# Conditional low-rank linear layers and token mixing with per-sample experts

A Trainium2 kernel in raw Bass, and a series of changes to it. Each change is traced through the code, then its result is given.

The kernel treats 64 samples of 64 by 512 as 32 pairs, one sample per partition half, and works through them in 8 quads of four pairs. For each quad the tensor engine multiplies the selected token matrices (`w2_sel`, `w3_now`; for quad 1 `w2_next`, `w3_next`) into `y_ps`, the scalar engine copies the product to `p_now`, and `mix` multiplies the rows of `x_raw` by it into the four banks of `y_ps`. The vector engine copies the result to `y_all`, high and low parts go to `yy`, and `apply` multiplies them by `g01` into `o_ps`, while `reduce` and `add_v` add the low-rank term through `z` and `v_sel`. The sync engine loads `x` and stores the output, and the GPSIMD engine gathers expert rows and places `u_sel`. Each engine runs its own stream, written out or, as partly in the sync and tensor engines, in `Fori` loops, and hand-placed semaphores such as `x_in`, `p_set`, `y_done`, `yf_set` and `o_done` order them.

## The inputs

The reference program's inputs, by name, type and shape:

~~~text
x: float32 [64, 64, 512]
itok_B_0_3: int32 [64]
itok_B_0_6: int32 [64]
itok_B_0_7: int32 [64]
itok_B_1_198: int32 [64]
L0_cond_W_base: float32 [512, 512]
L0_cond_Wt: float32 [512, 512]
L0_cond_A: float32 [4, 16, 512]
L0_cond_B_w: float32 [4, 512, 16]
L0_cond_Wp: float32 [512, 512]
L0_cond_scaling: float32 [4]
L1_cond_W: float32 [512, 512]
L1_cond_A: float32 [8, 16, 512]
L1_cond_Bm: float32 [8, 512, 16]
L1_cond_scalings: float32 [8]
L2_cond_weights: float32 [8, 64, 64]
L3_cond_weights: float32 [200, 64, 64]
~~~

## The kernel

This version passes the check below. Parts that the changes do not touch are left out, as marked.

~~~python
from contextlib import ExitStack
import concourse.bass as bass
from concourse import mybir
ALU = mybir.AluOpType
ACT = mybir.ActivationFunctionType
F32 = mybir.dt.float32
F32R = mybir.dt.float32r
I32 = mybir.dt.int32
PART = 128
BATCH = 64
SEQ = 64
D = 512
RANK = 16
E0 = 4
E1 = 8
E2 = 8
E3 = 200
KC = D // PART
PAIRS = BATCH * SEQ // PART
QUAD = 4
QUADS = PAIRS // QUAD
W3_FIRST = 12
W3_TURN = 4
R0 = E0 * RANK
R1 = E1 * RANK
EF = E0 * E1
ZR = 4 * RANK
W2J = E2 * SEQ // PART
def wait(eng, sem, value):
    if not isinstance(value, int) or value > 0:
        eng.wait_ge(sem, value)
def build(nc, x, e0_ids, e1_ids, e2_ids, e3_ids, w_base, w_t, a0, b0, w_p, s0, w1, a1, b1, s1, w2, w3, out):
    ctx = ExitStack()
    with ctx:
        def sb(name, shape, dt=F32, of=ctx):
            return of.enter_context(nc.sbuf_tensor(name, shape, dt))
        def sem(name):
            return ctx.enter_context(nc.semaphore(name))
        v_table = nc.dram_tensor("v_table", [EF * RANK + R1, D], F32, kind="Internal").ap()
# ... lines 40 to 97 left out
        v_tab = sb("v_tab", [PART, E1 // 2, D])
        u_tab = sb("u_tab", [PART, KC, E0 + E1, RANK])
        w2T = sb("w2T", [PART, E2, SEQ])
        w3_all = sb("w3_all", [PART, PAIRS, SEQ])
        p_now = sb("p_now", [PART, QUAD, SEQ])
        w2_sel = sb("w2_sel", [PART, QUAD, SEQ])
        w3_now = sb("w3_now", [PART, QUAD, SEQ])
        w2_next = sb("w2_next", [PART, QUAD, SEQ])
        w3_next = sb("w3_next", [PART, QUAD, SEQ])
        x_raw = sb("x_raw", [PART, QUAD, D])
        z = sb("z", [PART, 2, SEQ])
        y_ps = ctx.enter_context(nc.psum_tensor("y_ps", [PART, QUAD, D], F32))
        o_ps = [ctx.enter_context(nc.psum_tensor(f"o_ps{n}", [PART, D], F32)) for n in range(QUAD)]
        bank = [y_ps[:, 0, :], y_ps[:, 1, :], y_ps[:, 2, :], o_ps[2][:, :],
                o_ps[0][:, :], o_ps[1][:, :], y_ps[:, 3, :], o_ps[3][:, :]]
        ones_set = sem("ones_set")
        ident_set = sem("ident_set")
        ident2_set = sem("ident2_set")
        ids_in, ids_f_set = sem("ids_in"), sem("ids_f_set")
# ... lines 117 to 127 left out
        w3_plus = sem("w3_plus")
        setup_ps = sem("setup_ps")
        setup_act = sem("setup_act")
        setup_dve = sem("setup_dve")
        table_out = sem("table_out")
        iota_set, code_step, code_set, rows_set = sem("iota_set"), sem("code_step"), sem("code_set"), sem("rows_set")
        v_rows_set = sem("v_rows_set")
        w2_placed = sem("w2_placed")
        p_done, p_set = sem("p_done"), sem("p_set")
        x_in = [sem(f"x_in{h}") for h in range(2)]
        y_done, yh_set, yl_set = sem("y_done"), sem("yh_set"), sem("yl_set")
        yf_set = sem("yf_set")
        u_placed = sem("u_placed")
        z_done, z_set = sem("z_done"), sem("z_set")
        v_in = sem("v_in")
        v_done = sem("v_done")
        o_done, o_set, o_set_dve = sem("o_done"), sem("o_set"), sem("o_set_dve")
        o_out = [sem(f"o_out{h}") for h in range(2)]
        x_rows = x.rearrange("(n b) s d -> n (b s) d", b=2).rearrange("n p d -> p n d")
        out_rows = out.rearrange("(n b) s d -> n (b s) d", b=2).rearrange("n p d -> p n d")
        w3_flat = w3.rearrange("e c d -> (e c) d")
        ORDER = {"g1_0": 0, "g1_0d": 2, "g1_1": 1, "g1_2": 2, "g1_3": 6, "wpT_0": 0, "wpT_1": 1, "wpT_2": 2, "wpT_3": 6,
# ... lines 150 to 152 left out
        ACT_STEPS = ["g1_0", "g1_0d", "g1_1", "wb_high_1", "g1_2", "g1_3", "wpT_0", "wb_high_2", "wpT_2", "a1T", "wb_high_3",
                     "vu", "v0T", "gu1T", "v1", "vuT", "gu1", "v0g1", "v0g1_both",
                     "g01_0", "g01_1", "g01_2", "g01_3"]
        DVE_STEPS = ["wb_high_0", "wb_high_0d", "wb_low_0", "g1_0", "g1_0d", "g1_1", "wb_low_1", "g1_2", "g1_3",
                     "wpT_1", "wb_low_2", "wpT_3", "a0T", "a1T", "w2T_0", "w2T", "wb_low_3",
                     "vuT", "cross_lows", "cross", "cross_even", "cross_odd", "v0g1",
                     "v_2", "v_1", "v_3", "v_0",
                     "g01_0", "g01_1", "g01_2", "g01_3"]
        ACT_DONE = {name: n + 1 for n, name in enumerate(ACT_STEPS)}
        DVE_DONE = {name: n + 1 for n, name in enumerate(DVE_STEPS)}
        place = {name: n for n, name in enumerate(ORDER)}
        def y_of(u):
            at = D // 2 * (u % 2)
            return y_ps[:, u // 2 * 2:u // 2 * 2 + 2, at:at + D // 2].rearrange("p b (k t) -> p b k t", k=KC)
        p_bank = y_ps[:, 1, 0:QUAD * SEQ]
        last_halves = (o_ps[QUAD - 1][:, 0:D // 2], y_ps[:, 2, 0:D // 2])
        def y_count(i, u):
            return u + 1 if isinstance(i, int) and i == 0 else QUAD * i + (u + 2) % QUAD + 1
        def z_rows(u, b):
            at = SEQ // 2 * (2 * (u % 2) + (b + u // 2) % 2)
            return slice(at, at + SEQ // 2)
        def bank_of(name):
            return bank[ORDER[name]]
        block = ctx.enter_context(nc.Block())
        @block.sync
        def _(sp):
# ... lines 179 to 181 left out
            def load_wb(k):
                sp.dma_start(wb_sb[:, k, :], wb_rows[:, k, :]).then_inc(wb_in[k], 16)
# ... lines 184 to 191 left out
            sp.dma_start(a0_sb[:, :], a0.rearrange("e r d -> (e r) d")).then_inc(a0_in, 16)
            sp.dma_start(w2_sb[:, :, :], w2.rearrange("e (a j) d -> (e a) j d", j=W2J)).then_inc(w2_in, 16)
            sp.dma_start(s0_sb[:, :], s0.partition_broadcast(PART)).then_inc(b0_in, 16)
            sp.dma_start(b0_sb[:, :, :, :], b0.rearrange("e (p s) r -> p e s r", s=KC)).then_inc(b0_in, 16)
            sp.dma_start(wt_sb[:, :, :], w_t.rearrange("(c p) d -> p c d", p=PART)).then_inc(wt_in, 16)
            load_wb(3)
            sp.dma_start(s1_sb[:, :], s1.partition_broadcast(PART)).then_inc(b1_in, 16)
            sp.dma_start(b1_sb[:, :, :, :], b1.rearrange("e (p s) r -> p e s r", s=KC)).then_inc(b1_in, 16)
            def load(i, h):
                if isinstance(i, int) and i < 2:
                    wait(sp, y_done, 2 * i * (h + 1))
                else:
                    wait(sp, y_done, QUAD * (i - 1) + QUAD - 2 * h)
                sp.dma_start(x_raw[:, 2 * h:2 * h + 2, :],
                             x_rows[:, bass.ds(QUAD * i + 2 * h, 2), :]).then_inc(x_in[h], 16)
            def store_last(u):
                if u % 2 == 1 and u < QUAD - 1:
                    sp.wait_ge(o_set_dve, 2 * (QUADS - 1) + 1)
                else:
                    sp.wait_ge(o_set, 2 * (QUADS - 1) + (u + 1) // 2 + 1)
                sp.dma_start(out_rows[:, PAIRS - QUAD + u, :], o_sb[:, u, :]).then_inc(o_out[u // 2], 16)
            def store(i, h):
                sp.wait_ge(o_set, 2 * i + h + 1)
                sp.wait_ge(o_set_dve, 2 * i + h + 1)
                sp.dma_start(out_rows[:, bass.ds(QUAD * i + 2 * h, 2), :],
                             o_sb[:, 2 * h:2 * h + 2, :]).then_inc(o_out[h], 16)
            for h in range(2):
                load(0, h)
            sp.wait_ge(setup_act, ACT_DONE["v1"])
            sp.dma_start(v_table[EF * RANK:, :], v1[:, :]).then_inc(table_out, 16)
            load(1, 0)
            for g in (2, 1, 3, 0):
                sp.wait_ge(setup_dve, DVE_DONE[f"v_{g}"])
                sp.dma_start(v_table[PART * g:PART * g + PART, :], v_tab[:, g, :]).then_inc(table_out, 16)
            load(1, 1)
            sp.wait_ge(v_in, 32)
            for h in (1, 0):
                load(2, h)
            store(0, 0)
            def turn(i, more=True):
                store(i - 1, 1)
                if more:
                    for h in (1, 0):
                        load(i + 2, h)
                store(i, 0)
            with sp.Fori(1, QUADS - 2) as i:
                turn(i)
            turn(QUADS - 2, more=False)
            store(QUADS - 2, 1)
            for u in range(QUAD - 1):
                store_last(u)
            for half in range(2):
                if half == 0:
                    sp.wait_ge(o_set_dve, 2 * QUADS)
                else:
                    sp.wait_ge(o_set, 2 * QUADS + 1)
                to = slice(D // 2 * half, D // 2 * half + D // 2)
                sp.dma_start(out_rows[:, PAIRS - 1, to], o_sb[:, QUAD - 1, to]).then_inc(o_out[1], 16)
            for h in range(2):
                sp.wait_ge(o_out[h], 16 * (QUADS - 1) + 32 + 16 * h)
        @block.gpsimd
        def _(pool):
# ... lines 254 to 264 left out
            def gather_w3(pairs):
                for j in pairs:
                    pool.indirect_dma_start(
                        out=w3_all[:, j, :], out_offset=None, in_=w3_flat,
                        in_offset=bass.IndirectOffsetOnAxis(ap=w3_rows[:, j:j + 1], axis=0)
                    ).then_inc(w3_in[min(j // QUAD, 2)] if j < W3_FIRST else w3_more, 16)
            def fetch_v(i):
                wait(pool, v_done, 2 * QUAD * i)
                for h in range(2):
                    pool.indirect_dma_start(
                        out=v_sel[:, h, :], out_offset=None, in_=v_table,
                        in_offset=bass.IndirectOffsetOnAxis(ap=v_rows[:, h, i:i + 1], axis=0)
                    ).then_inc(v_in, 16)
            def place_u(i, h):
                code = pool.value_load(ef_code2[0:1, bass.ds(QUAD // 2 * i + h, 1)], min_val=0, max_val=(E0 * E1) ** 4 - 1)
                for u in range(2):
                    for b in range(2):
                        at = 5 * (2 * u + b)
                        for part, e in ((0, (code >> at) & (E0 - 1)), (1, ((code >> (at + 2)) & (E1 - 1)) + E0)):
                            nc.gpsimd.tensor_copy(
                                u_sel[2 * h + u][:, :, b, RANK * part:RANK * part + RANK],
                                u_tab[:, :, bass.ds(e, 1), :].rearrange("p k a r -> p k (a r)")
                            ).then_inc(u_placed, 1)
            def plus_wb(k):
                pool.wait_ge(wb_in[k], 16)
                blk = wb_sb[:, k, PART * k:PART * k + PART]
                nc.gpsimd.tensor_tensor(blk, blk, ident[:, :], ALU.add).then_inc(wb_plus, 1)
            for k in range(KC):
                pool.wait_ge(w1_in[k], 16)
                blk = w1_sb[:, k, k, :]
                nc.gpsimd.tensor_tensor(blk, blk, ident[:, :], ALU.add).then_inc(w1_plus, 1)
                if k < 2:
                    plus_wb(k)
            pool.wait_ge(rows_set, 1)
            gather_w3(range(0, 1))
            plus_wb(2)
            gather_w3(range(1, 5))
            plus_wb(3)
            gather_w3(range(5, W3_FIRST - 1))
            pool.wait_ge(code_set, 1)
            pool.wait_ge(setup_act, ACT_DONE["gu1"])
            for h in range(2):
                place_u(0, h)
            gather_w3(range(W3_FIRST - 1, W3_FIRST))
            def gather_turn(i):
                first = W3_FIRST + W3_TURN * i
                if first < PAIRS:
                    wait(pool, w3_more, 16 * W3_TURN * i)
                    gather_w3(range(first, first + W3_TURN))
            pool.wait_ge(z_done, 1)
            place_u(1, 0)
            pool.wait_ge(y_done, QUAD)
            pool.wait_ge(table_out, 16 * (1 + E1 // 2))
            pool.wait_ge(v_rows_set, 4)
            fetch_v(0)
            pool.wait_ge(z_done, 2)
            place_u(1, 1)
            pool.wait_ge(y_done, 2 * QUAD)
            gather_turn(0)
            fetch_v(1)
            for i in range(1, QUADS - 1):
                pool.wait_ge(z_done, i + 2)
                place_u(i + 1, 0)
                fetch_v(i + 1)
# ... lines 329 to 331 left out
        def _(act):
            for n, t in enumerate((e0_ids, e1_ids, e2_ids, e3_ids)):
                act.dma_start(ids_row[:, n, :], t.partition_broadcast(1)).then_inc(ids_in, 16)
            def read(name, dst, src):
                act.wait_ge(setup_ps, place[name] + 1)
                nc.scalar.activation(dst, src, ACT.Copy).then_inc(setup_act, 1)
            def high(dst, src):
                nc.scalar.activation(dst, src, ACT.Copy).then_inc(setup_act, 1)
            def high_wb(k):
                act.wait_ge(wb_plus, k + 1)
                high(wb[:, 0, k, :], wb_sb[:, k, :])
            def read_g1(k):
                read(f"g1_{k}", g1[:, 0, k, :], bank_of(f"g1_{k}"))
# ... lines 345 to 363 left out
            read("gu1", u_tab[:, :, E0:, :].rearrange("p k f r -> p k (f r)"),
                 bank_of("gu1").rearrange("p (k r) -> p k r", k=KC))
            def high_y(i, u):
                act.wait_ge(yf_set, y_count(i, u))
                wait(act, o_done, QUAD * (i - 1) + u + 1)
                nc.scalar.activation(yy[u][:, :, 0, :], y_all[u][:, :, :], ACT.Copy).then_inc(yh_set, 1)
            def copy_p(i):
                act.wait_ge(p_done, 2 * QUAD * (i + 1))
                wait(act, y_done, QUAD * i)
                nc.scalar.activation(p_now[:, :, :], p_bank.rearrange("p (n d) -> p n d", d=SEQ),
                                     ACT.Copy).then_inc(p_set, 1)
            def copy_half_z(h):
                act.wait_ge(z_done, h + 1)
                nc.scalar.activation(z[:, h, :], y_ps[:, 0, SEQ * h:SEQ * h + SEQ], ACT.Copy).then_inc(z_set, 1)
            def copy_z(i, bank):
                act.wait_ge(z_done, i + 2)
                act.wait_ge(v_done, 2 * QUAD * i)
                nc.scalar.activation(z[:, :, :], bank[:, 0:2 * SEQ].rearrange("p (h t) -> p h t", h=2),
                                     ACT.Copy).then_inc(z_set, 1)
            def copy_out(i, u, by=None):
                if by is None:
                    act.wait_ge(o_done, QUAD * i + u + 1)
                else:
                    act.wait_ge(v_done, by)
                wait(act, o_out[u // 2], 16 * i)
                nc.scalar.activation(o_sb[:, u, :], o_ps[u][:, :], ACT.Copy).then_inc(o_set, 1)
            def turn(i, more=True):
                if more:
                    copy_p(i + 1)
                high_y(i, 3)
                copy_z(i, o_ps[0] if more else y_ps[:, 0, :])
                if more:
                    high_y(i + 1, 0)
                    copy_out(i, 0)
                    high_y(i + 1, 1)
                    copy_out(i, 2)
                    high_y(i + 1, 2)
# ... lines 401 to 404 left out
            def read_g01(k):
                read(f"g01_{k}", g01[:, 0, k, :], bank_of(f"g01_{k}"))
# ... lines 407 to 426 left out
            copy_out(QUADS - 1, 2)
            act.wait_ge(o_done, PAIRS + 1)
            act.wait_ge(o_out[1], 16 * (QUADS - 1))
            nc.scalar.activation(o_sb[:, QUAD - 1, D // 2:], last_halves[1], ACT.Copy).then_inc(o_set, 1)
        @block.vector
        def _(dve):
            def link(ins):
                steps[0] += 1
                ins.then_inc(code_step, 1)
                dve.wait_ge(code_step, steps[0])
            steps = [0]
            def find_w3_rows():
                dve.wait_ge(iota_set, 1)
                for b in range(2):
                    half = slice(SEQ * b, SEQ * b + SEQ)
                    link(nc.vector.tensor_scalar(lane64[half, :], lane[half, :], float(-SEQ * b), None, ALU.add))
                    last = nc.vector.scalar_tensor_tensor(
                        out=w3_rows[half, :], in0=ids[half, 3, :].rearrange("p (j b) -> p b j", b=2)[:, b],
                        scalar=float(SEQ), in1=lane64[half, :], op0=ALU.mult, op1=ALU.add)
                    if b == 0:
                        link(last)
                last.then_inc(rows_set, 1)
            def find_row_shift():
                dve.wait_ge(iota_set, 1)
                even = owner[:, :].rearrange("p (j two) -> p two j", two=2)[:, 0]
                link(nc.vector.tensor_tensor(is_e2[:, :], even[:, 0:2], even[:, 2:4], ALU.add))
                link(nc.vector.tensor_tensor(is_e[:, :], is_e2[:, 0:1], is_e2[:, 1:2], ALU.add))
                for g in range(4):
                    rows = slice(2 * RANK * g, 2 * RANK * g + 2 * RANK)
                    link(nc.vector.scalar_tensor_tensor(
                        out=row_shift[rows, :], in0=is_e[rows, :], scalar=float(RANK - EF * RANK), in1=lane[rows, 0:1],
                        op0=ALU.mult, op1=ALU.add))
                    link(nc.vector.tensor_scalar(row_shift[rows, :], row_shift[rows, :],
                                                 float(EF * RANK - RANK - 2 * RANK * g), None, ALU.add))
            def find_v_rows():
# ... lines 462 to 467 left out
                for g in range(4):
# ... lines 469 to 471 left out
                    nc.vector.scalar_tensor_tensor(
                        out=v_rows[rows, :, :], in0=pick, scalar=float(RANK),
                        in1=row_shift[rows, :].unsqueeze(2).to_broadcast([2 * RANK, 2, QUADS]),
                        op0=ALU.mult, op1=ALU.add).then_inc(v_rows_set, 1)
            def scale(n, b_in, b_sb, b_by, s_sb):
                dve.wait_ge(b_in, 32)
                nc.vector.tensor_tensor(b_by[:, :, :, :].rearrange("p s e r -> p e s r"), b_sb[:, :, :, :],
                                        s_sb[:, :].unsqueeze(2).unsqueeze(3).to_broadcast([PART, n, KC, RANK]),
                                        ALU.mult).then_inc(b_scaled, 1)
            def read(name, dst, src, in1, op):
                dve.wait_ge(setup_ps, place[name] + 1)
                nc.vector.tensor_tensor(dst, src, in1, op).then_inc(setup_dve, 1)
            def low(dst, src, high, ready):
                dve.wait_ge(setup_act, ACT_DONE[ready])
                nc.vector.tensor_tensor(dst, src, high.bitcast(F32), ALU.subtract).then_inc(setup_dve, 1)
            def read_low(name, dst, src, high):
                dve.wait_ge(setup_act, ACT_DONE[name])
                read(name, dst, src, high.bitcast(F32), ALU.subtract)
            def low_wb(k):
                if k == 0:
                    dve.wait_ge(setup_dve, DVE_DONE["wb_high_0d"])
                    nc.vector.tensor_tensor(wb[:, 1, 0, :], wb_sb[:, 0, :], wb[:, 0, 0, :].bitcast(F32),
                                            ALU.subtract).then_inc(setup_dve, 1)
                else:
                    low(wb[:, 1, k, :], wb_sb[:, k, :], wb[:, 0, k, :], f"wb_high_{k}")
            def low_g1(k):
                read_low(f"g1_{k}", g1[:, 1, k, :], bank_of(f"g1_{k}"), g1[:, 0, k, :])
# ... lines 499 to 501 left out
            for b in range(2):
                half = slice(SEQ * b, SEQ * b + SEQ)
                nc.vector.tensor_copy(ident2[half, :], ident[half, half]).then_inc(ident2_set, 1)
            find_row_shift()
            dve.wait_ge(wb_in[0], 16)
# ... lines 507 to 516 left out
            dve.wait_ge(ids_spread, 1)
            nc.vector.tensor_copy(ids[:, :, :].rearrange("p n b -> p (n b)"), y_ps[:, 3, 0:4 * BATCH]).then_inc(ids_set, 1)
            dve.wait_ge(ids_set, 1)
            find_w3_rows()
# ... lines 521 to 539 left out
            def copy(name, dst, src):
                dve.wait_ge(setup_ps, place[name] + 1)
                nc.vector.tensor_copy(dst, src).then_inc(setup_dve, 1)
# ... lines 543 to 554 left out
            def copy_y(i, u):
                dve.wait_ge(y_done, QUAD * i + (QUAD if (u >= 2) == (isinstance(i, int) and i == 0) else 2))
                wait(dve, z_done, u // 2 + 1 if isinstance(i, int) and i == 1 else i + 1 if not isinstance(i, int) or i > 1 else 0)
                wait(dve, yl_set, QUAD * (i - 1) + u + 1)
                nc.vector.tensor_copy(y_all[u][:, :, :].rearrange("p k (b t) -> p b k t", b=2),
                                      y_of(u)).then_inc(yf_set, 1)
            def low_y(i, u):
                dve.wait_ge(yh_set, QUAD * i + u + 1)
                wait(dve, o_done, QUAD * (i - 1) + u + 1)
                nc.vector.tensor_tensor(yy[u][:, :, 1, :], y_all[u][:, :, :],
                                        yy[u][:, :, 0, :].bitcast(F32), ALU.subtract).then_inc(yl_set, 1)
            def add_w3(i, to=w3_now):
                if isinstance(i, int) and i < 3:
                    dve.wait_ge(w3_in[i], 16 * QUAD if i < 2 else 16 * (W3_FIRST - 2 * QUAD))
                else:
                    dve.wait_ge(w3_more, 16 * W3_TURN * (i - 2))
                if to is w3_now:
                    wait(dve, p_done, 2 * QUAD * i)
                nc.vector.tensor_tensor(to[:, :, :], w3_all[:, bass.ds(QUAD * i, QUAD), :], ident2[:, :].unsqueeze(1).to_broadcast([PART, QUAD, SEQ]),
                                        ALU.add).then_inc(w3_plus, 1)
            def load_g(i):
                return dve.value_load(g_code[0:1, bass.ds(i, 1)], min_val=0, max_val=E2 ** (2 * QUAD) - 1)
            def place_w2(i, to=w2_sel, code=None, pairs=range(QUAD)):
                if to is w2_sel:
                    wait(dve, p_done, 2 * QUAD * i)
                if code is None:
                    code = load_g(i)
                for u in pairs:
                    for b in range(2):
                        g = (code >> (3 * (2 * u + b))) & (E2 - 1)
                        rows = slice(SEQ * b, SEQ * b + SEQ)
                        nc.vector.tensor_copy(to[rows, u, :],
                                              w2T[rows, bass.ds(g, 1), :].rearrange("p a c -> p (a c)")
                                              ).then_inc(w2_placed, 1)
            def copy_out(i, u, by=None):
                if by is None:
                    dve.wait_ge(o_done, QUAD * i + u + 1)
                else:
                    dve.wait_ge(v_done, by)
                wait(dve, o_out[u // 2], 16 * i)
                nc.vector.tensor_copy(o_sb[:, u, :], o_ps[u][:, :]).then_inc(o_set_dve, 1)
            def turn(i, ahead=True, more=True):
                copy_out(i - 1, 3)
                low_y(i, 3)
                if more:
                    for u in (2, 3, 0, 1):
                        copy_y(i + 1, u)
                if ahead:
                    place_w2(i + 2)
                    add_w3(i + 2)
                if more:
                    low_y(i + 1, 0)
                    copy_out(i, 1)
                    low_y(i + 1, 1)
                    low_y(i + 1, 2)
# ... lines 610 to 623 left out
            read("cross", cross_sum[:, :], bank_of("cross")[:, 0:R0], cross_sum[:, :], ALU.add)
            dve.wait_ge(setup_dve, DVE_DONE["cross"])
            nc.vector.tensor_tensor(cross[:, 0, :], cross_sum[:, :], is_e[:, :].to_broadcast([PART, R0]),
                                    ALU.mult).then_inc(setup_dve, 1)
            dve.wait_ge(setup_dve, DVE_DONE["cross_even"])
            nc.vector.tensor_tensor(cross[:, 1, :], cross_sum[:, :], cross[:, 0, :],
# ... lines 630 to 640 left out
            def low_g01(t):
                read_low(f"g01_{t}", g01[:, 1, t, :], bank_of(f"g01_{t}"), g01[:, 0, t, :])
# ... lines 643 to 661 left out
            copy_out(QUADS - 1, 1)
            dve.wait_ge(o_done, PAIRS)
            dve.wait_ge(o_out[1], 16 * (QUADS - 1))
            nc.vector.tensor_copy(o_sb[:, QUAD - 1, 0:D // 2], last_halves[0]).then_inc(o_set_dve, 1)
        @block.tensor
        def _(pe):
            def free_bank(name):
                last = None
                for before in list(ORDER)[:place[name]]:
                    if ORDER[before] == ORDER[name]:
                        last = before
                if last in ACT_DONE:
                    pe.wait_ge(setup_act, ACT_DONE[last])
                if last in DVE_DONE:
                    pe.wait_ge(setup_dve, DVE_DONE[last])
            def mm(dst, lhsT, rhs, start, stop):
                return nc.tensor.matmul(dst, lhsT, rhs, start=start, stop=stop)
            def gu1T_part(chunks):
                for k in chunks:
                    for a, b in ((0, 0), (0, 1), (1, 0)):
                        last = mm(bank_of("gu1T"), a1T[:, a, k, :], wb[:, b, k, :],
                                  k == 0 and a == b == 0, k == KC - 1 and a == 1)
                return last
            def flip(name, src, chunks, rows=PART):
                for k in range(chunks):
                    last = nc.tensor.transpose(bank_of(name)[:, rows * k:rows * k + rows],
                                               src[:, PART * k:PART * k + PART], ident[0:rows, 0:rows])
                last.then_inc(setup_ps, 1)
            def g01_part(k, t, parts):
                for a, b in parts:
                    last = mm(bank_of(f"g01_{t}"), wb[:, a, k, PART * t:PART * t + PART], g1[:, b, k, :],
                              k == 0 and a == b == 0, k == KC - 1 and a == 1)
                return last
            def g01_high():
                pe.wait_ge(setup_act, ACT_DONE["g1_0d"])
                pe.wait_ge(setup_dve, DVE_DONE["wb_high_0"])
                for t in (1, 2, 3, 0):
                    if t == 0:
                        pe.wait_ge(setup_dve, DVE_DONE["wb_high_0d"])
                    g01_part(0, t, ((0, 0),))
            def g01_step(k, blocks=range(KC)):
                pe.wait_ge(setup_dve, max(DVE_DONE["g1_0d" if k == 0 else f"g1_{k}"], DVE_DONE[f"wb_low_{k}"]))
                for t in blocks:
                    last = g01_part(k, t, ((0, 1), (1, 0)) if k == 0 else ((0, 0), (0, 1), (1, 0)))
                    if k == KC - 1:
                        last.then_inc(setup_ps, 1)
            def keep_warm(count):
                for _ in range(count):
                    nc.tensor.transpose(o_ps[3][:, 0:PART], ident[:, :], ident[:, :])
            pe.wait_ge(ident_set, 1)
            keep_warm(9)
            def flip_w1(k):
                pe.wait_ge(w1_plus, k + 1)
                for c in range(KC):
                    last = nc.tensor.transpose(bank_of(f"g1_{k}")[:, PART * c:PART * c + PART],
                                               w1_sb[:, k, c, :], ident[:, :])
                last.then_inc(setup_ps, 1)
# ... lines 719 to 729 left out
            mm(y_ps[:, 3, 0:4 * BATCH], ones_row[:, :], ids_f[:, :, :].rearrange("p n b -> p (n b)"),
               True, True).then_inc(ids_spread, 1)
            flip_w1(2)
            g01_step(1)
# ... lines 734 to 789 left out
            pe.wait_ge(setup_act, ACT_DONE["gu1T"])
            flip("gu1", gu1T, KC)
            def token_ready(i):
                pe.wait_ge(w2_placed, 2 * QUAD * (i + 1))
                pe.wait_ge(w3_plus, i + 1)
            def token_mix(i):
                w2_of, w3_of = (w2_next, w3_next) if isinstance(i, int) and i == 1 else (w2_sel, w3_now)
                for u in range(QUAD):
                    for b in range(2):
                        rows = slice(SEQ * b, SEQ * b + SEQ)
                        mm(p_bank[rows, SEQ * u:SEQ * u + SEQ], w2_of[rows, u, :], w3_of[rows, u, :],
                           True, True).then_inc(p_done, 1)
            def mix_ready(i, h):
                pe.wait_ge(x_in[h], 16 * (i + 1))
                pe.wait_ge(p_set, i + 1)
            def mix(h):
                for u in range(2 * h, 2 * h + 2):
                    for k in range(KC):
                        for half in range(2):
                            to = slice(SEQ * half, SEQ * half + SEQ)
                            col = D // 2 * (u % 2) + SEQ * k
                            d = PART * k + SEQ * half
                            for b in range(2):
                                rows = slice(SEQ * b, SEQ * b + SEQ)
                                last = mm(y_ps[to, 2 * h + b, col:col + SEQ], x_raw[rows, u, d:d + SEQ], p_now[rows, u, :],
                                          True, True)
                    last.then_inc(y_done, 1)
            def apply(i, u, first=False, behind_v=False, ready=None):
                pe.wait_ge(yl_set, QUAD * i + u + 1)
                for k in range(KC):
                    if first:
                        pe.wait_ge(setup_dve, DVE_DONE[f"g01_{k}"])
                    mm(o_ps[u][:, :], yy[u][:, k, 0, :], g01[:, 0, k, :], k == 0 and not behind_v, False)
                    mm(o_ps[u][:, :], yy[u][:, k, 0, :], g01[:, 1, k, :], False, False)
                    if k == KC - 1 and ready is not None:
                        ready()
                    last = mm(o_ps[u][:, :], yy[u][:, k, 1, :], g01[:, 0, k, :], False, behind_v and k == KC - 1)
                last.then_inc(o_done, 1)
            def v_ready(i):
                pe.wait_ge(z_set, i + 2)
                pe.wait_ge(v_in, 16 * 2 * (i + 1))
                wait(pe, o_set, 2 * i)
                wait(pe, o_set_dve, 2 * i)
            def add_v(opened, whole=QUAD):
                for u in range(QUAD):
                    for b in range(2):
                        rows, to = z_rows(u, b), slice(SEQ * b, SEQ * b + SEQ)
                        if u >= whole:
                            mm(last_halves[0][to, :], z[rows, u // 2, :], v_sel[rows, u // 2, 0:D // 2], True, False)
                            mm(last_halves[1][to, :], z[rows, u // 2, :], v_sel[rows, u // 2, D // 2:], True, False).then_inc(v_done, 1)
                            continue
                        mm(o_ps[u][to, :], z[rows, u // 2, :], v_sel[rows, u // 2, :],
                           u >= opened, u < opened).then_inc(v_done, 1)
            def place_ready(i):
                pe.wait_ge(u_placed, 4 * QUAD * (i + 1))
            def next_ready(i):
                pe.wait_ge(yf_set, QUAD * i + QUAD)
                token_ready(i + 1)
            def reduce(bank, h, ready=None):
                for k in range(KC):
                    if k == KC - 1 and ready is not None:
                        ready()
                    for u in range(2 * h, 2 * h + 2):
                        for b in range(2):
                            done = mm(bank[z_rows(u, b), SEQ * h:SEQ * h + SEQ], u_sel[u][:, k, b, :],
                                      y_all[u][:, k, SEQ * b:SEQ * b + SEQ], k == 0, k == KC - 1)
                return done
            def burst(i):
                token_mix(i + 1)
                place_ready(i)
                for h in range(2):
                    pe.wait_ge(x_in[h], 16 * (i + 2))
                pe.wait_ge(o_set, 2 * i - 1)
                reduce(o_ps[0], 0)
                reduce(o_ps[0], 1, lambda: pe.wait_ge(p_set, i + 2)).then_inc(z_done, 1)
                mix(1)
                mix(0)
                v_ready(i)
                add_v(0)
            def outputs(i, ready=None):
                for u in range(QUAD):
                    apply(i, u, behind_v=True, ready=ready if u == QUAD - 1 else None)
            pe.wait_ge(setup_act, ACT_DONE["v1"])
            token_ready(0)
            token_mix(0)
            free_bank("v0g1")
            pe.wait_ge(setup_dve, DVE_DONE["g1_3"])
            for k in range(KC):
                both = (0, v0T[:, k, :, :].rearrange("p h r -> p (h r)"), PART)
                high = (1, v0T[:, k, 0, :], R0)
                for b, lhsT, n in ((high, both) if k == KC - 1 else (both, high)):
                    last = mm(bank_of("v0g1")[0:n, :], lhsT, g1[:, b, k, :], k == 0 and b == 0, k == KC - 1 and b == 0)
            last.then_inc(setup_ps, 1)
            pe.wait_ge(setup_act, ACT_DONE["gu1"])
            mix_ready(0, 0)
            mix(0)
            g01_step(3, range(0, 2))
            pe.wait_ge(yf_set, 2)
            pe.wait_ge(setup_dve, DVE_DONE["cross_odd"])
            for g in range(E1 // 2):
                free_bank(f"v_{g}")
            for g in range(E1 // 2):
                rows = slice(2 * RANK * g, 2 * RANK * g + 2 * RANK)
                mm(bank_of(f"v_{g}"), cross[rows, :, :].rearrange("p f r -> p (f r)"), v1[rows, :],
                   True, True).then_inc(setup_ps, 1)
            g01_step(3, range(2, KC))
            pe.wait_ge(u_placed, 4 * 2)
            pe.wait_ge(setup_dve, DVE_DONE["v_2"])
            reduce(y_ps[:, 0, :], 0).then_inc(z_done, 1)
            mix_ready(0, 1)
            pe.wait_ge(setup_dve, DVE_DONE["v_3"])
            mix(1)
            token_ready(1)
            pe.wait_ge(setup_dve, DVE_DONE["v_0"])
            token_mix(1)
            for u in range(2):
                apply(0, u, first=True)
            pe.wait_ge(yf_set, QUAD)
            place_ready(0)
            pe.wait_ge(z_set, 1)
            reduce(y_ps[:, 0, :], 1).then_inc(z_done, 1)
            mix_ready(1, 1)
            mix(1)
            mix_ready(1, 0)
            pe.wait_ge(z_set, 2)
            mix(0)
            apply(0, 2, first=True)
            v_ready(0)
            add_v(3)
            apply(0, 3, behind_v=True, ready=lambda: next_ready(1))
            burst(1)
            with pe.Fori(1, QUADS - 2) as i:
                outputs(i, lambda: next_ready(i + 1))
                burst(i + 1)
            outputs(QUADS - 2)
            pe.wait_ge(yf_set, QUAD * QUADS)
            place_ready(QUADS - 1)
            reduce(y_ps[:, 0, :], 0)
            reduce(y_ps[:, 0, :], 1).then_inc(z_done, 1)
            pe.wait_ge(o_set, 2 * (QUADS - 1))
            apply(QUADS - 1, 0)
            v_ready(QUADS - 1)
            add_v(1, whole=QUAD - 1)
            for u in range(1, QUAD - 1):
                apply(QUADS - 1, u, behind_v=True)
            pe.wait_ge(yl_set, PAIRS)
            for half in range(2):
                to = slice(D // 2 * half, D // 2 * half + D // 2)
                for k in range(KC):
                    for a, g in ((0, 0), (0, 1), (1, 0)):
                        last = mm(last_halves[half], yy[QUAD - 1][:, k, a, :], g01[:, g, k, to],
                                  False, k == KC - 1 and a == 1)
                last.then_inc(o_done, 1)
_INS = ['x', 'itok_B_0_3', 'itok_B_0_6', 'itok_B_0_7', 'itok_B_1_198',
        'L0_cond_W_base', 'L0_cond_Wt', 'L0_cond_A', 'L0_cond_B_w', 'L0_cond_Wp', 'L0_cond_scaling',
        'L1_cond_W', 'L1_cond_A', 'L1_cond_Bm', 'L1_cond_scalings', 'L2_cond_weights', 'L3_cond_weights']
def kernel(**inputs):
# ... lines 947 to 952 left out
    for name in _INS:
        a = _np.ascontiguousarray(inputs[name])
        arrays[f"in_{name}_dram"] = a
        args.append(nc.dram_tensor(f"in_{name}_dram", a.shape, _mybir.dt.from_np(a.dtype), kind="ExternalInput").ap())
    args.append(nc.dram_tensor("out_dram", (BATCH, SEQ, D), F32, kind="ExternalOutput").ap())
# ... lines 958 to 961 left out
~~~

## The check

Each version is built for the chip and then run in the instruction-level simulator with its race detector on. The run must end, and the outputs must be finite and agree with the reference within bounds. A version can fail by a data race (a PSUM bank conflict among them), a semaphore race, a deadlock, NaN or inf, wrong values, a read of memory that it has not written, or a refusal by the build. The simulator fills memory that was never written with NaN and refuses most reads of bytes that still belong to an earlier tile.

## Change 1, to the kernel above

This one passes the check and is taken as given; a later change starts from it.

~~~diff
--- before.py
+++ after.py
@@ -306,7 +306,7 @@
             for h in range(2):
                 place_u(0, h)
             gather_w3(range(W3_FIRST - 1, W3_FIRST))
-            def gather_turn(i):
+            def gather_turn(i, part=range(W3_TURN)):
                 first = W3_FIRST + W3_TURN * i
                 if first < PAIRS:
                     wait(pool, w3_more, 16 * W3_TURN * i)
~~~

## Change 2, to the kernel above

~~~diff
--- before.py
+++ after.py
@@ -21,6 +21,7 @@
 QUADS = PAIRS // QUAD
 W3_FIRST = 12
 W3_TURN = 4
+CROSSED = 2
 R0 = E0 * RANK
 R1 = E1 * RANK
 EF = E0 * E1
@@ -165,6 +166,11 @@
             at = D // 2 * (u % 2)
             return y_ps[:, u // 2 * 2:u // 2 * 2 + 2, at:at + D // 2].rearrange("p b (k t) -> p b k t", k=KC)
         p_bank = y_ps[:, 1, 0:QUAD * SEQ]
+        def crossed(i):
+            return not isinstance(i, int) or i >= CROSSED
+        def token_rows(i, u, b):
+            at = SEQ * ((b + u) % 2 if crossed(i) else b)
+            return slice(at, at + SEQ)
         last_halves = (o_ps[QUAD - 1][:, 0:D // 2], y_ps[:, 2, 0:D // 2])
         def y_count(i, u):
             return u + 1 if isinstance(i, int) and i == 0 else QUAD * i + (u + 2) % QUAD + 1
@@ -223,21 +229,22 @@
             for g in (2, 1, 3, 0):
                 sp.wait_ge(setup_dve, DVE_DONE[f"v_{g}"])
                 sp.dma_start(v_table[PART * g:PART * g + PART, :], v_tab[:, g, :]).then_inc(table_out, 16)
-            load(1, 1)
-            sp.wait_ge(v_in, 32)
+            for h in range(2):
+                load(2, h)
             for h in (1, 0):
-                load(2, h)
+                load(3, h)
             store(0, 0)
+            store(0, 1)
             def turn(i, more=True):
-                store(i - 1, 1)
                 if more:
                     for h in (1, 0):
                         load(i + 2, h)
                 store(i, 0)
-            with sp.Fori(1, QUADS - 2) as i:
+                store(i, 1)
+            turn(1, more=False)
+            with sp.Fori(2, QUADS - 2) as i:
                 turn(i)
             turn(QUADS - 2, more=False)
-            store(QUADS - 2, 1)
             for u in range(QUAD - 1):
                 store_last(u)
             for half in range(2):
@@ -370,8 +377,13 @@
             def copy_p(i):
                 act.wait_ge(p_done, 2 * QUAD * (i + 1))
                 wait(act, y_done, QUAD * i)
-                nc.scalar.activation(p_now[:, :, :], p_bank.rearrange("p (n d) -> p n d", d=SEQ),
-                                     ACT.Copy).then_inc(p_set, 1)
+                if crossed(i):
+                    nc.scalar.activation(p_now[:, :, :].rearrange("p (v w) d -> p w v d", w=2),
+                                         y_ps[:, 1:3, 0:2 * SEQ].rearrange("p w (v d) -> p w v d", d=SEQ),
+                                         ACT.Copy).then_inc(p_set, 1)
+                else:
+                    nc.scalar.activation(p_now[:, :, :], p_bank.rearrange("p (n d) -> p n d", d=SEQ),
+                                         ACT.Copy).then_inc(p_set, 1)
             def copy_half_z(h):
                 act.wait_ge(z_done, h + 1)
                 nc.scalar.activation(z[:, h, :], y_ps[:, 0, SEQ * h:SEQ * h + SEQ], ACT.Copy).then_inc(z_set, 1)
@@ -439,10 +451,17 @@
                 dve.wait_ge(iota_set, 1)
                 for b in range(2):
                     half = slice(SEQ * b, SEQ * b + SEQ)
+                    plain = QUAD * CROSSED
                     link(nc.vector.tensor_scalar(lane64[half, :], lane[half, :], float(-SEQ * b), None, ALU.add))
+                    link(nc.vector.scalar_tensor_tensor(
+                        out=w3_rows[half, 0:plain], in0=ids[half, 3, 0:2 * plain].rearrange("p (j b) -> p b j", b=2)[:, b],
+                        scalar=float(SEQ), in1=lane64[half, 0:plain], op0=ALU.mult, op1=ALU.add))
+                    step = 3 - 2 * b
                     last = nc.vector.scalar_tensor_tensor(
-                        out=w3_rows[half, :], in0=ids[half, 3, :].rearrange("p (j b) -> p b j", b=2)[:, b],
-                        scalar=float(SEQ), in1=lane64[half, :], op0=ALU.mult, op1=ALU.add)
+                        out=w3_rows[half, plain:].rearrange("p (i c) -> p c i", c=2),
+                        in0=ids[half, 3, 2 * plain:].rearrange("p (i c) -> p c i", c=4)[:, b:b + step + 1:step],
+                        scalar=float(SEQ), in1=lane64[half, plain:].rearrange("p (i c) -> p c i", c=2),
+                        op0=ALU.mult, op1=ALU.add)
                     if b == 0:
                         link(last)
                 last.then_inc(rows_set, 1)
@@ -582,7 +601,7 @@
                 for u in pairs:
                     for b in range(2):
                         g = (code >> (3 * (2 * u + b))) & (E2 - 1)
-                        rows = slice(SEQ * b, SEQ * b + SEQ)
+                        rows = token_rows(i, u, b)
                         nc.vector.tensor_copy(to[rows, u, :],
                                               w2T[rows, bass.ds(g, 1), :].rearrange("p a c -> p (a c)")
                                               ).then_inc(w2_placed, 1)
@@ -796,9 +815,10 @@
                 w2_of, w3_of = (w2_next, w3_next) if isinstance(i, int) and i == 1 else (w2_sel, w3_now)
                 for u in range(QUAD):
                     for b in range(2):
-                        rows = slice(SEQ * b, SEQ * b + SEQ)
-                        mm(p_bank[rows, SEQ * u:SEQ * u + SEQ], w2_of[rows, u, :], w3_of[rows, u, :],
-                           True, True).then_inc(p_done, 1)
+                        rows, to = token_rows(i, u, b), slice(SEQ * b, SEQ * b + SEQ)
+                        out_p = (y_ps[to, 1 + u % 2, SEQ * (u // 2):SEQ * (u // 2) + SEQ] if crossed(i)
+                                 else p_bank[to, SEQ * u:SEQ * u + SEQ])
+                        mm(out_p, w2_of[rows, u, :], w3_of[rows, u, :], True, True).then_inc(p_done, 1)
             def mix_ready(i, h):
                 pe.wait_ge(x_in[h], 16 * (i + 1))
                 pe.wait_ge(p_set, i + 1)
~~~

The change crosses the token operands' partition halves from quad `CROSSED` on, puts their products in two `y_ps` banks, and reorders the sync engine's loads and stores. Two things are to be checked: whether each `x_in[h]` count that `mix_ready` and `burst` wait for is reachable and stands for that quad's rows in `x_raw`, and whether `w3_rows` and `w2_sel` agree on each token's half.

`load(i, h)` is the line that raises `x_in[h]`, by 16 per call. The sync engine now calls `load(0, 0)`, `load(0, 1)`, `load(1, 0)`, then `load(2, 0)`, `load(2, 1)`, `load(3, 1)` and `load(3, 0)`. The call `load(1, 1)` is gone, so pairs 6 and 7 never reach `x_raw`, and ahead of `load(2, 0)` the count of `x_in[1]` is 16.

The tensor engine finishes the two `mix` calls of quad 0, each adding 2 to `y_done`, which makes 4. Its next `mix` stands behind `mix_ready(1, 1)`, which needs `x_in[1]` at 32. The sync engine stands at `load(2, 0)`, which needs `y_done` at `QUAD * (i - 1) + QUAD - 2 * h`, 8. Only quad 1's `mix` calls lead from 4 to 8. `load(2, 1)`, which would bring `x_in[1]` to 32, is queued behind `load(2, 0)`. The circle is closed.

The second place holds: for odd pairs from quad 2 on, `w3_rows` puts token 1 in rows 0 to 63 and token 0 above, as `token_rows` does. `token_mix` first uses those operands in `burst(1)`, after the blocked `mix_ready(1, 1)`.

Verdict: it deadlocks.

Result: the version deadlocked.

~~~text
DeadlockException: Deadlock detected!
simulate(): machine quiescent with 5 timeline(s) still parked — deadlock:
  Core 0: PE waits for SP, SP waits for PE.
  The program has branches, so an instruction said to be still to come may never run.
  Core 0: PE is stuck at I-3491 (EventSemaphore, just before kernel.py:697): x_in1 (Sem144) is 16 and must be >= 32. SP I-87 (DMACopy, kernel.py:211) would add 16, but comes 1 instruction after I-85, where SP is stuck; 2 more instructions would add to it.
  Core 0: SP is stuck at I-85 (DMACopy, kernel.py:211): y_done (Sem145) is 4 and must be >= 8. PE I-3507 (Matmult, kernel.py:697) would add 1, but comes 16 instructions after I-3491, where PE is stuck; 11 more instructions would add to it.
[cut]
~~~

## Change 3, on top of change 1

~~~diff
--- before.py
+++ after.py
@@ -104,7 +104,8 @@
         w3_now = sb("w3_now", [PART, QUAD, SEQ])
         w2_next = sb("w2_next", [PART, QUAD, SEQ])
         w3_next = sb("w3_next", [PART, QUAD, SEQ])
-        x_raw = sb("x_raw", [PART, QUAD, D])
+        x_even = sb("x_even", [PART, QUAD, D])
+        x_odd = sb("x_odd", [PART, QUAD, D])
         z = sb("z", [PART, 2, SEQ])
         y_ps = ctx.enter_context(nc.psum_tensor("y_ps", [PART, QUAD, D], F32))
         o_ps = [ctx.enter_context(nc.psum_tensor(f"o_ps{n}", [PART, D], F32)) for n in range(QUAD)]
@@ -134,7 +135,8 @@
         v_rows_set = sem("v_rows_set")
         w2_placed = sem("w2_placed")
         p_done, p_set = sem("p_done"), sem("p_set")
-        x_in = [sem(f"x_in{h}") for h in range(2)]
+        x_even_in = [sem(f"x_even_in{h}") for h in range(2)]
+        x_odd_in = [sem(f"x_odd_in{h}") for h in range(2)]
         y_done, yh_set, yl_set = sem("y_done"), sem("yh_set"), sem("yl_set")
         yf_set = sem("yf_set")
         u_placed = sem("u_placed")
@@ -164,6 +166,12 @@
         def y_of(u):
             at = D // 2 * (u % 2)
             return y_ps[:, u // 2 * 2:u // 2 * 2 + 2, at:at + D // 2].rearrange("p b (k t) -> p b k t", k=KC)
+        def x_of(i):
+            return x_even if isinstance(i, int) and i in (0, 2) else x_odd
+        def x_in(i, h):
+            if isinstance(i, int) and i in (0, 2):
+                return x_even_in[h], 16 * (i // 2 + 1)
+            return x_odd_in[h], 16 if isinstance(i, int) and i == 1 else 16 * (i - 1)
         p_bank = y_ps[:, 1, 0:QUAD * SEQ]
         last_halves = (o_ps[QUAD - 1][:, 0:D // 2], y_ps[:, 2, 0:D // 2])
         def y_count(i, u):
@@ -198,12 +206,13 @@
             sp.dma_start(s1_sb[:, :], s1.partition_broadcast(PART)).then_inc(b1_in, 16)
             sp.dma_start(b1_sb[:, :, :, :], b1.rearrange("e (p s) r -> p e s r", s=KC)).then_inc(b1_in, 16)
             def load(i, h):
-                if isinstance(i, int) and i < 2:
-                    wait(sp, y_done, 2 * i * (h + 1))
+                if isinstance(i, int) and i < 4:
+                    if i >= 2:
+                        sp.wait_ge(y_done, 2 * h + 2 if i == 2 else 2 * QUAD - 2 * h)
                 else:
-                    wait(sp, y_done, QUAD * (i - 1) + QUAD - 2 * h)
-                sp.dma_start(x_raw[:, 2 * h:2 * h + 2, :],
-                             x_rows[:, bass.ds(QUAD * i + 2 * h, 2), :]).then_inc(x_in[h], 16)
+                    sp.wait_ge(y_done, QUAD * (i - 1) + QUAD - 2 * h)
+                sp.dma_start(x_of(i)[:, 2 * h:2 * h + 2, :],
+                             x_rows[:, bass.ds(QUAD * i + 2 * h, 2), :]).then_inc(x_in(i, h)[0], 16)
             def store_last(u):
                 if u % 2 == 1 and u < QUAD - 1:
                     sp.wait_ge(o_set_dve, 2 * (QUADS - 1) + 1)
@@ -215,11 +224,11 @@
                 sp.wait_ge(o_set_dve, 2 * i + h + 1)
                 sp.dma_start(out_rows[:, bass.ds(QUAD * i + 2 * h, 2), :],
                              o_sb[:, 2 * h:2 * h + 2, :]).then_inc(o_out[h], 16)
-            for h in range(2):
-                load(0, h)
+            for i in range(2):
+                for h in range(2):
+                    load(i, h)
             sp.wait_ge(setup_act, ACT_DONE["v1"])
             sp.dma_start(v_table[EF * RANK:, :], v1[:, :]).then_inc(table_out, 16)
-            load(1, 0)
             for g in (2, 1, 3, 0):
                 sp.wait_ge(setup_dve, DVE_DONE[f"v_{g}"])
                 sp.dma_start(v_table[PART * g:PART * g + PART, :], v_tab[:, g, :]).then_inc(table_out, 16)
@@ -800,9 +809,9 @@
                         mm(p_bank[rows, SEQ * u:SEQ * u + SEQ], w2_of[rows, u, :], w3_of[rows, u, :],
                            True, True).then_inc(p_done, 1)
             def mix_ready(i, h):
-                pe.wait_ge(x_in[h], 16 * (i + 1))
+                pe.wait_ge(*x_in(i, h))
                 pe.wait_ge(p_set, i + 1)
-            def mix(h):
+            def mix(i, h):
                 for u in range(2 * h, 2 * h + 2):
                     for k in range(KC):
                         for half in range(2):
@@ -811,7 +820,7 @@
                             d = PART * k + SEQ * half
                             for b in range(2):
                                 rows = slice(SEQ * b, SEQ * b + SEQ)
-                                last = mm(y_ps[to, 2 * h + b, col:col + SEQ], x_raw[rows, u, d:d + SEQ], p_now[rows, u, :],
+                                last = mm(y_ps[to, 2 * h + b, col:col + SEQ], x_of(i)[rows, u, d:d + SEQ], p_now[rows, u, :],
                                           True, True)
                     last.then_inc(y_done, 1)
             def apply(i, u, first=False, behind_v=False, ready=None):
@@ -857,13 +866,15 @@
             def burst(i):
                 token_mix(i + 1)
                 place_ready(i)
-                for h in range(2):
-                    pe.wait_ge(x_in[h], 16 * (i + 2))
                 pe.wait_ge(o_set, 2 * i - 1)
+                def x_ready():
+                    pe.wait_ge(p_set, i + 2)
+                    for h in range(2):
+                        pe.wait_ge(*x_in(i + 1, h))
                 reduce(o_ps[0], 0)
-                reduce(o_ps[0], 1, lambda: pe.wait_ge(p_set, i + 2)).then_inc(z_done, 1)
-                mix(1)
-                mix(0)
+                reduce(o_ps[0], 1, x_ready).then_inc(z_done, 1)
+                mix(i + 1, 1)
+                mix(i + 1, 0)
                 v_ready(i)
                 add_v(0)
             def outputs(i, ready=None):
@@ -882,7 +893,7 @@
             last.then_inc(setup_ps, 1)
             pe.wait_ge(setup_act, ACT_DONE["gu1"])
             mix_ready(0, 0)
-            mix(0)
+            mix(0, 0)
             g01_step(3, range(0, 2))
             pe.wait_ge(yf_set, 2)
             pe.wait_ge(setup_dve, DVE_DONE["cross_odd"])
@@ -898,7 +909,7 @@
             reduce(y_ps[:, 0, :], 0).then_inc(z_done, 1)
             mix_ready(0, 1)
             pe.wait_ge(setup_dve, DVE_DONE["v_3"])
-            mix(1)
+            mix(0, 1)
             token_ready(1)
             pe.wait_ge(setup_dve, DVE_DONE["v_0"])
             token_mix(1)
@@ -909,10 +920,10 @@
             pe.wait_ge(z_set, 1)
             reduce(y_ps[:, 0, :], 1).then_inc(z_done, 1)
             mix_ready(1, 1)
-            mix(1)
+            mix(1, 1)
             mix_ready(1, 0)
             pe.wait_ge(z_set, 2)
-            mix(0)
+            mix(1, 0)
             apply(0, 2, first=True)
             v_ready(0)
             add_v(3)
~~~

The change replaces `x_raw` with `x_even` and `x_odd`, each with its own semaphores, and issues the first two quads' loads at the start. Two things are to be checked: whether `x_of` and `load`'s `y_done` waits keep each buffer's quad intact until `mix` has read it, and whether each half is loaded once per quad, so that `x_odd_in` counts mean what `mix_ready` and `burst` assume.

`x_of` gives quads 0 and 2 `x_even` and all others `x_odd`. `load(2, h)` waits for `y_done` at `2 * h + 2`, the count after quad 0's half `h`. Quad 3's loads wait for 12 and 10, past quad 1's 8; quad 4's wait for 16 and 14, when quad 3's half is read. No quad's rows are replaced early by another's.

The opening loop now issues `load(1, 0)` and `load(1, 1)`. The later `load(1, 0)` is removed, but `load(1, 1)` ahead of `sp.wait_ge(v_in, 32)` remains, so `x_odd[:, 2:4, :]` is written twice. Below quad 2, `load` waits for nothing. The sync engine's waits in between are on `setup_act` and `setup_dve`; the tensor engine passes `DVE_DONE["v_0"]` before `mix_ready(1, 1)` reads `x_odd_in[1]`. The Trainium skill's page "DMA: Bandwidth & Descriptors" says that one queue does not order two DMAs' writes. They race.

Both carry the same rows, so the bytes end up the same. The surplus count is the harm: `x_odd_in[1]` reaches 32, quad 3's value, without quad 3's rows. That wait comes later.

Verdict: it fails with a data race.

Result: the version failed with a data race.

~~~text
RaceCondition: Single-core race (core 0)
WRITE(x_odd) without proper synchronization with prior op WRITE(x_odd) that updates x_odd_in1 to 16, but this WRITE only waited on x_odd_in1 >= 0. Both are SDMA packets (numbered per (queue, engine) ring, over the whole run, in the order their producers registered them): prior is packets on HWDGE queue of SP (qSPDynamicHW) engines 0,1,2,3,4,5,6,7,8,9,10,11,12,13,14,15 (#21 on engine 0); current is packets on HWDGE queue of SP (qSPDynamicHW) engines 0,1,2,3,4,5,6,7,8,9,10,11,12,13,14,15 (#27 on engine 0): same ring (engine 0), but no packet from #21 up to (not including) #27 carries DMB or WB,  [cut]
[cut]
~~~

## Change 4, to the kernel above

~~~diff
--- before.py
+++ after.py
@@ -21,6 +21,7 @@
 QUADS = PAIRS // QUAD
 W3_FIRST = 12
 W3_TURN = 4
+CROSSED = 2
 R0 = E0 * RANK
 R1 = E1 * RANK
 EF = E0 * E1
@@ -165,6 +166,11 @@
             at = D // 2 * (u % 2)
             return y_ps[:, u // 2 * 2:u // 2 * 2 + 2, at:at + D // 2].rearrange("p b (k t) -> p b k t", k=KC)
         p_bank = y_ps[:, 1, 0:QUAD * SEQ]
+        def crossed(i):
+            return not isinstance(i, int) or i >= CROSSED
+        def token_rows(i, u, b):
+            at = SEQ * ((b + u) % 2 if crossed(i) else b)
+            return slice(at, at + SEQ)
         last_halves = (o_ps[QUAD - 1][:, 0:D // 2], y_ps[:, 2, 0:D // 2])
         def y_count(i, u):
             return u + 1 if isinstance(i, int) and i == 0 else QUAD * i + (u + 2) % QUAD + 1
@@ -370,8 +376,13 @@
             def copy_p(i):
                 act.wait_ge(p_done, 2 * QUAD * (i + 1))
                 wait(act, y_done, QUAD * i)
-                nc.scalar.activation(p_now[:, :, :], p_bank.rearrange("p (n d) -> p n d", d=SEQ),
-                                     ACT.Copy).then_inc(p_set, 1)
+                if crossed(i):
+                    nc.scalar.activation(p_now[:, :, :].rearrange("p (v w) d -> p w v d", w=2),
+                                         y_ps[:, 1:3, 0:2 * SEQ].rearrange("p w (v d) -> p w v d", d=SEQ),
+                                         ACT.Copy).then_inc(p_set, 1)
+                else:
+                    nc.scalar.activation(p_now[:, :, :], p_bank.rearrange("p (n d) -> p n d", d=SEQ),
+                                         ACT.Copy).then_inc(p_set, 1)
             def copy_half_z(h):
                 act.wait_ge(z_done, h + 1)
                 nc.scalar.activation(z[:, h, :], y_ps[:, 0, SEQ * h:SEQ * h + SEQ], ACT.Copy).then_inc(z_set, 1)
@@ -439,10 +450,17 @@
                 dve.wait_ge(iota_set, 1)
                 for b in range(2):
                     half = slice(SEQ * b, SEQ * b + SEQ)
+                    plain = QUAD * CROSSED
                     link(nc.vector.tensor_scalar(lane64[half, :], lane[half, :], float(-SEQ * b), None, ALU.add))
+                    link(nc.vector.scalar_tensor_tensor(
+                        out=w3_rows[half, 0:plain], in0=ids[half, 3, 0:2 * plain].rearrange("p (j b) -> p b j", b=2)[:, b],
+                        scalar=float(SEQ), in1=lane64[half, 0:plain], op0=ALU.mult, op1=ALU.add))
+                    step = 3 - 2 * b
                     last = nc.vector.scalar_tensor_tensor(
-                        out=w3_rows[half, :], in0=ids[half, 3, :].rearrange("p (j b) -> p b j", b=2)[:, b],
-                        scalar=float(SEQ), in1=lane64[half, :], op0=ALU.mult, op1=ALU.add)
+                        out=w3_rows[half, plain:].rearrange("p (i c) -> p c i", c=2),
+                        in0=ids[half, 3, 2 * plain:].rearrange("p (i c) -> p c i", c=4)[:, b:b + step + 1:step],
+                        scalar=float(SEQ), in1=lane64[half, plain:].rearrange("p (i c) -> p c i", c=2),
+                        op0=ALU.mult, op1=ALU.add)
                     if b == 0:
                         link(last)
                 last.then_inc(rows_set, 1)
@@ -582,7 +600,7 @@
                 for u in pairs:
                     for b in range(2):
                         g = (code >> (3 * (2 * u + b))) & (E2 - 1)
-                        rows = slice(SEQ * b, SEQ * b + SEQ)
+                        rows = token_rows(i, u, b)
                         nc.vector.tensor_copy(to[rows, u, :],
                                               w2T[rows, bass.ds(g, 1), :].rearrange("p a c -> p (a c)")
                                               ).then_inc(w2_placed, 1)
@@ -796,9 +814,10 @@
                 w2_of, w3_of = (w2_next, w3_next) if isinstance(i, int) and i == 1 else (w2_sel, w3_now)
                 for u in range(QUAD):
                     for b in range(2):
-                        rows = slice(SEQ * b, SEQ * b + SEQ)
-                        mm(p_bank[rows, SEQ * u:SEQ * u + SEQ], w2_of[rows, u, :], w3_of[rows, u, :],
-                           True, True).then_inc(p_done, 1)
+                        rows, to = token_rows(i, u, b), slice(SEQ * b, SEQ * b + SEQ)
+                        out_p = (y_ps[to, 1 + u % 2, SEQ * (u // 2):SEQ * (u // 2) + SEQ] if crossed(i)
+                                 else p_bank[to, SEQ * u:SEQ * u + SEQ])
+                        mm(out_p, w2_of[rows, u, :], w3_of[rows, u, :], True, True).then_inc(p_done, 1)
             def mix_ready(i, h):
                 pe.wait_ge(x_in[h], 16 * (i + 1))
                 pe.wait_ge(p_set, i + 1)
@@ -866,9 +885,24 @@
                 mix(0)
                 v_ready(i)
                 add_v(0)
+            def apply_two(i, h, ready=None):
+                two = (2 * h, 2 * h + 1)
+                for u in two:
+                    pe.wait_ge(yl_set, QUAD * i + u + 1)
+                for k in range(KC):
+                    for a, g in ((0, 0), (0, 1), (1, 0)):
+                        closes = k == KC - 1 and a == 1
+                        if closes and ready is not None:
+                            ready()
+                        for cross in range(2):
+                            for half in range(2):
+                                u, of = two[(half + cross) % 2], slice(SEQ * half, SEQ * half + SEQ)
+                                last = mm(o_ps[u][:, :], yy[u][of, k, a, :], g01[of, g, k, :], False, closes and cross == 1)
+                                if closes and cross == 1:
+                                    last.then_inc(o_done, 1)
             def outputs(i, ready=None):
-                for u in range(QUAD):
-                    apply(i, u, behind_v=True, ready=ready if u == QUAD - 1 else None)
+                for h in range(2):
+                    apply_two(i, h, ready=ready if h == 1 else None)
             pe.wait_ge(setup_act, ACT_DONE["v1"])
             token_ready(0)
             token_mix(0)
~~~

The change crosses the token operands' partition halves from quad `CROSSED` on and makes `outputs` apply pairs in twos, with 64-row matmuls alternating between two `o_ps` banks. Two things are to be checked: whether matmuls from different row halves never write one `o_ps` bank at the same time, and whether an `o_done` count of `QUAD * i + u + 1` means that `o_ps[u]` is complete.

In `apply_two` the inner loops issue four matmuls for each `k` and `(a, g)`: pair `two[0]` from rows 0 to 63, `two[1]` from rows 64 to 127, `two[1]` from rows 0 to 63, and `two[0]` from rows 64 to 127. Each writes all 128 partitions and 512 columns of its `o_ps[u]`. The second and third therefore write one bank, `o_ps[1]` when `h` is 0, from different row halves, back to back with no wait between them.

The Trainium skill's page "PSUM — Partial Sum Buffer" says that two matmuls from different row tiles must not write one bank and quadrant together, and that at four or more columns the chip reports a collision. Alternating separates the first from the second and the third from the fourth, but not the second from the third, so the race arises in the first group, at `k` = 0.

`o_done` holds a second fault. At the closing step, `half` = 0 finishes `two[1]` and raises `o_done` to `QUAD * i + 2 * h + 1`, while `two[0]` still lacks its last matmul. `copy_out(i, 0)` takes that count as `o_ps[0]` complete. It is met later, because `closes` needs `k == KC - 1`.

Verdict: it fails with a data race.

Result: the version failed with a data race.

~~~text
PsumBankConflict: PSUM bank conflict (core 0): PE WRITE(o_ps1) and the earlier PE WRITE(o_ps1) both use PSUM bank 5, partitions 0-31, and nothing orders them: the earlier instruction is PE instruction #503 and engine PE is only synchronized with PE instructions through #429. PSUM collision: two Tensor Engine matmuls from different row tiles (stationary operands at SBUF partitions 64 and 0, tiling mode 64x128) write the same PSUM bank quadrant (partitions 0-127 and 0-127) without ordering. The PE array runs different row tiles of one tiling mode concurrently; on trn2 this is NRT error 1004 (PSUM_COLLISION) at 4 or more fp32 columns per matmul and silently wrong sums at 1-2 columns. Order the two with a semaphore wait, or put them on different banks. (neuron-cc's scheduler fences such pairs, in a pass concourse does not run; Tile serializes the accesses to each PSUM bank.)
[cut]
~~~
